# A change to a kernel

A Trainium2 kernel in Tile for eight cores. Each change is traced through the code before it is run; then its result is given, and at the end why.

## The inputs

From the reference program:

~~~python
kernel_name = 'mk_seq_postln_d1_jaxref_r8_36a04b'
_drawn_inputs = setup_float32
def setup_float32(seed: int=0):
    np.random.seed(seed)
    _w = jnp.asarray
    def _L0_attn_setup():
        import jax, jax.numpy as jnp
        import numpy as np
        B, S, D_IN = (2, 256, 128)
        D_OUT, H, WINDOW = (128, 16, 64)
        HD = D_OUT // H
        key = jax.random.key(0)
        k1, k2, k3, k4 = jax.random.split(key, 4)
        scale_in = 1.0 / np.sqrt(D_IN)
        scale_out = 1.0 / np.sqrt(D_OUT)
        return {'x': jax.random.normal(k1, (B, S, D_IN), dtype=jnp.float32), 'w_qkv': jax.random.normal(k2, (3 * D_OUT, D_IN), dtype=jnp.float32) * scale_in, 'w_out': jax.random.normal(k3, (D_OUT, D_OUT), dtype=jnp.float32) * scale_out, 'b_out': jax.random.normal(k4, (D_OUT,), dtype=jnp.float32) * scale_out}
    _L0_attn_in = _L0_attn_setup()
    def _L0_ffn_setup():
        import jax, jax.numpy as jnp
        import numpy as np
        B, S, H = (2, 128, 128)
        DFF = 256
        E = 8
        TOPK = 2
        def _expert_ffn(x, w1, b1, w2, b2, wg, bg, w3, b3):
            x1 = jnp.einsum('bsh,hf->bsf', x, w1) + b1
            x2 = jnp.einsum('bsh,hf->bsf', x, w2) + b2
            z = x1 * x2
            s = jax.nn.silu(jnp.einsum('bsf,fg->bsg', z, wg) + bg)
            return jnp.einsum('bsg,gh->bsh', s, w3) + b3
        key = jax.random.key(0)
        ks = jax.random.split(key, 12)
        sc = 0.02
        return {'x': jax.random.normal(ks[0], (B, S, H), jnp.float32), 'gate_w': jax.random.normal(ks[1], (H, E), jnp.float32) * sc, 'gate_b': jnp.zeros((E,), jnp.float32), 'w1': jax.random.normal(ks[2], (E, H, DFF), jnp.float32) * sc, 'b1': jnp.zeros((E, DFF), jnp.float32), 'w2': jax.random.normal(ks[3], (E, H, DFF), jnp.float32) * sc, 'b2': jnp.zeros((E, DFF), jnp.float32), 'wg': jax.random.normal(ks[4], (E, DFF, DFF), jnp.float32) * sc, 'bg': jnp.zeros((E, DFF), jnp.float32), 'w3': jax.random.normal(ks[5], (E, DFF, H), jnp.float32) * sc, 'b3': jnp.zeros((E, H), jnp.float32)}
    _L0_ffn_in = _L0_ffn_setup()
    _d = {'L0_attn_x': _L0_attn_in['x'], 'L0_attn_w_qkv': _L0_attn_in['w_qkv'], 'L0_attn_w_out': _L0_attn_in['w_out'], 'L0_attn_b_out': _L0_attn_in['b_out'], 'L0_ffn_gate_w': _L0_ffn_in['gate_w'], 'L0_ffn_gate_b': _L0_ffn_in['gate_b'], 'L0_ffn_w1': _L0_ffn_in['w1'], 'L0_ffn_b1': _L0_ffn_in['b1'], 'L0_ffn_w2': _L0_ffn_in['w2'], 'L0_ffn_b2': _L0_ffn_in['b2'], 'L0_ffn_wg': _L0_ffn_in['wg'], 'L0_ffn_bg': _L0_ffn_in['bg'], 'L0_ffn_w3': _L0_ffn_in['w3'], 'L0_ffn_b3': _L0_ffn_in['b3']}
    _x0 = _d['L0_attn_x']
    _d['L0_attn_x'] = jax.random.normal(jax.random.fold_in(jax.random.key(0), 1), (4, 512, 128), dtype=_x0.dtype)
    del _x0
    return _d
def setup_float32(seed=0):
    import zlib
    import numpy as np
    out = dict(_drawn_inputs(seed))
    spreads = {'L0_ffn_gate_b': (0.0, 0.1),
     'L0_ffn_b1': (0.0, 0.8),
     'L0_ffn_b2': (0.0, 0.8),
     'L0_ffn_bg': (0.0, 0.7),
     'L0_ffn_b3': (0.0, 0.8)}
    factors = {'L0_ffn_w1': 8.0, 'L0_ffn_w2': 8.0, 'L0_ffn_wg': 8.0, 'L0_ffn_w3': 4.668}
    for name, (base, spread) in spreads.items():
        noise = np.random.default_rng([zlib.crc32(name.encode()), seed]).standard_normal(out[name].shape)
        drawn = base * np.exp(spread * noise) if base else spread * noise
        out[name] = jnp.asarray(drawn.astype(out[name].dtype))
    for name, factor in factors.items():
        out[name] = (out[name] * factor).astype(out[name].dtype)
    return out
def setup_inputs():
    return {k: jnp.asarray(v).astype(jnp.bfloat16) for k, v in setup_float32(0).items()}
~~~

## The kernel

This version passes the check below.

~~~python
import numpy as np
import ml_dtypes
from concourse import bass, mybir
BF = mybir.dt.bfloat16
F32 = mybir.dt.float32
ACT = mybir.ActivationFunctionType
ALU = mybir.AluOpType
ET = mybir.EngineType
AX = mybir.AxisListType
NEG = -1.0e30
E = 8
def input_shard_spec():
    return {"L0_attn_x": (("core_a", "core_b"), None, None)}
def _constants():
    p = np.arange(128)
    ident = np.eye(128, dtype=np.float32)
    onehot = (p[:, None] % 32 == p[None, :] % 32).astype(np.float32)
    headsel = ((p[:, None] // 8) % 4 == np.arange(4)[None, :]).astype(np.float32)
    negsel = -((p[:, None] % 32) == np.arange(8)[None, :]).astype(np.float32)
    q = (p % 32)[:, None]
    j = np.arange(128)[None, :]
    gen_t = [np.where((j > 32 * qq + q) & (j <= 32 * qq + q + 64), 0.0, NEG) for qq in range(2)]
    common = np.concatenate([ident, onehot, headsel, negsel] + gen_t, axis=1)
    by_parity = []
    for par in range(2):
        cols = []
        k = np.arange(96)[None, :]
        for b in range(4):
            ok = (k > q) & (k <= q + 64)
            if par == 0:
                ok = ok & (32 * b - 64 + k >= 0)
            cols.append(np.where(ok, 0.0, NEG))
        for qq in range(2):
            ok = (j > 32 * qq + q) & (j <= 32 * qq + q + 64)
            if par == 0:
                ok = ok & (j >= 64)
            cols.append(np.where(ok, 0.0, NEG))
        by_parity.append(np.concatenate(cols, axis=1))
    return common.astype(ml_dtypes.bfloat16), np.stack(by_parity).astype(ml_dtypes.bfloat16)
def kernel(tc, ins, outs):
    nc = tc.nc
    out = outs[0]
    x = ins["L0_attn_x"]
    common_np, parity_np = _constants()
    common_d = nc.inline_tensor(common_np, name="attn_common")
    parity_d = nc.inline_tensor(parity_np, name="attn_parity")
    pid = nc.sync.partition_id()
    par = nc.sync.snap(pid & 1)
    with tc.sbuf_pool(name="sb", bufs=1) as sb, tc.sbuf_pool(name="wk", bufs=3) as wk, \
            tc.psum_pool(name="pa", bufs=4) as pa, tc.psum_pool(name="pb", bufs=4) as pb, \
            tc.manual_schedule(engines={ET.PE, ET.Activation, ET.DVE, ET.Pool}):
        def bank_a(dtype=F32, n=512):
            return pa.tile([128, n], dtype, name="psa", tag="psa")
        def bank_b(dtype=F32, n=512):
            return pb.tile([128, n], dtype, name="psb", tag="psb")
        def hi(ap):
            n = ap.shape[-1]
            return ap.bitcast(BF)[:, 1:2 * n:2]
        x_sb = sb.tile([128, 2, 128], BF, name="x_sb")
        halo = sb.tile([64, 128], BF, name="halo")
        cst = sb.tile([128, common_np.shape[1]], BF, name="cst")
        pcst = sb.tile([128, 640], BF, name="pcst")
        wqkv = sb.tile([128, 3, 128], BF, name="wqkv")
        wout = sb.tile([128, 128], BF, name="wout")
        bout = sb.tile([1, 128], BF, name="bout")
        brow = sb.tile([32, 128], BF, name="brow")
        bgrow = sb.tile([8, 256], BF, name="bgrow")
        gw = sb.tile([128, 8], BF, name="gw")
        gb = sb.tile([1, 8], BF, name="gb")
        b3 = sb.tile([8, 128], BF, name="b3")
        w1 = sb.tile([128, E, 256], BF, name="w1")
        w2 = sb.tile([128, E, 256], BF, name="w2")
        wg = sb.tile([128, E, 2, 256], BF, name="wg")
        w3 = sb.tile([128, E, 2, 128], BF, name="w3")
        nc.scalar.dma_start(out=wqkv[:], in_=ins["L0_attn_w_qkv"][:, :].rearrange("(t p) i -> p t i", p=128))
        nc.scalar.dma_start(out=cst[:], in_=common_d[:, :])
        nc.sync.dma_start(out=x_sb[:], in_=x[0, bass.ds(par * 256, 256), :].rearrange("(p c) f -> p c f", c=2))
        nc.sync.dma_start(out=halo[:], in_=x[0, 192:256, :])
        nc.sync.dma_start(out=pcst[:], in_=parity_d[bass.ds(par, 1), :, :].rearrange("o p f -> p (o f)"))
        nc.sync.dma_start(out=wout[:], in_=ins["L0_attn_w_out"][:, :])
        nc.sync.dma_start(out=bout[:], in_=ins["L0_attn_b_out"][:].unsqueeze(0))
        nc.sync.dma_start(out=brow[0:16, :], in_=ins["L0_ffn_b1"][:, :].rearrange("e (c p) -> (e c) p", c=2))
        nc.sync.dma_start(out=brow[16:32, :], in_=ins["L0_ffn_b2"][:, :].rearrange("e (c p) -> (e c) p", c=2))
        nc.sync.dma_start(out=bgrow[:], in_=ins["L0_ffn_bg"][:, :])
        nc.sync.dma_start(out=gw[:], in_=ins["L0_ffn_gate_w"][:, :])
        nc.sync.dma_start(out=gb[:], in_=ins["L0_ffn_gate_b"][:].unsqueeze(0))
        nc.sync.dma_start(out=b3[:], in_=ins["L0_ffn_b3"][:, :])
        for h in range(2):
            s = slice(4 * h, 4 * h + 4)
            nc.sync.dma_start(out=w1[:, s, :], in_=ins["L0_ffn_w1"][s, :, :].rearrange("e h f -> h e f"))
            nc.sync.dma_start(out=w2[:, s, :], in_=ins["L0_ffn_w2"][s, :, :].rearrange("e h f -> h e f"))
            nc.sync.dma_start(out=wg[:, s, :, :], in_=ins["L0_ffn_wg"][s, :, :].rearrange("e (k p) g -> p e k g", k=2))
            nc.sync.dma_start(out=w3[:, s, :, :], in_=ins["L0_ffn_w3"][s, :, :].rearrange("e (p k) h -> p e k h", k=2))
        ident = cst[:, 0:128]
        onehot = cst[:, 128:256]
        headsel = cst[:, 256:260]
        negsel = cst[:, 260:268]
        mask_t = cst[:, 268:524]
        mask_s0 = pcst[:, 0:384]
        mask_t0 = pcst[:, 384:640]
        ones = sb.tile([1, 128], BF, name="ones")
        nhalf = sb.tile([128, 2], F32, name="nhalf")
        m = sb.tile([128, 2, 2, 128], BF, name="m")
        zero = sb.tile([128, 512], BF, name="zero")
        identf = sb.tile([128, 128], F32, name="identf")
        gwf = sb.tile([128, 8], F32, name="gwf")
        K32 = sb.tile([128, 320], F32, name="K32")
        Kl = sb.tile([128, 320], BF, name="Kl")
        Q32 = sb.tile([128, 8, 4, 32], F32, name="Q32")
        Ql = sb.tile([128, 8, 4, 32], BF, name="Ql")
        V32 = sb.tile([128, 4, 4, 33], F32, name="V32")
        Vl = sb.tile([128, 4, 4, 32], BF, name="Vl")
        Kh = hi(K32[:])
        Qh = hi(Q32[:].rearrange("p a b c -> p (a b c)")).rearrange("p (a b c) -> p a b c", a=8, b=4)
        Vh = hi(V32[:].rearrange("p a b c -> p (a b c)")).rearrange("p (a b c) -> p a b c", a=4, b=4)
        nc.vector.memset(zero[:], 0.0)
        nc.gpsimd.memset(m[:].rearrange("p a b c -> p (a b c)"), 0.0)
        nc.gpsimd.memset(V32[:, :, :, 32:33], 1.0)
        nc.gpsimd.memset(ones[:], 1.0)
        nc.gpsimd.memset(nhalf[:], -0.5)
        warm = sb.tile([128, 1], F32, name="warm")
        nc.scalar.activation(out=warm[:], in_=nhalf[:, 0:1], func=ACT.Exp)
        d_ps = bank_b()
        for _ in range(6):
            nc.tensor.matmul(d_ps[:], lhsT=zero[:, 0:128], rhs=zero[:], start=True, stop=True)
        wT = sb.tile([128, 3, 128], BF, name="wT")
        woT = sb.tile([128, 128], BF, name="woT")
        woP = sb.tile([128, 128], BF, name="woP")
        xT = sb.tile([128, 320], BF, name="xT")
        t_ps = bank_a(BF, 384)
        for t in range(3):
            nc.tensor.transpose(t_ps[:, t * 128:(t + 1) * 128], wqkv[:, t, :], ident)
        nc.scalar.copy(wT[:].rearrange("p a b -> p (a b)"), t_ps[:])
        x_ps = bank_a(BF, 320)
        for c in range(2):
            nc.tensor.transpose(x_ps[:, 64 + c * 128:64 + (c + 1) * 128], x_sb[:, c, :], ident)
        nc.tensor.transpose(x_ps[:, 0:64], halo[:], ident[0:64, 0:64])
        nc.vector.tensor_copy(xT[:, 64:320].rearrange("h (p c) -> h c p", c=2),
                              x_ps[:, 64:320].rearrange("h (c p) -> h c p", c=2))
        nc.scalar.copy(xT[:, 0:64], x_ps[:, 0:64])
        for _ in range(6):
            nc.tensor.matmul(d_ps[:, 0:128], lhsT=zero[:, 0:128], rhs=zero[:, 0:128], start=True, stop=True)
        rg = [slice(32 * g, 32 * g + 32) for g in range(4)]
        flat = lambda ap: ap.rearrange("p a b c -> p (a b c)")
        q_ps = bank_b()
        nc.tensor.matmul(q_ps[:, 0:256], lhsT=wT[:, 0, :], rhs=xT[:, 64:320], start=True, stop=True)
        k_ps = bank_b()
        nc.tensor.matmul(k_ps[:, 0:320], lhsT=wT[:, 1, :], rhs=xT[:], start=True, stop=True)
        nc.scalar.copy(K32[:], k_ps[:, 0:320])
        nc.gpsimd.tensor_tensor(out=Kl[:], in0=K32[:], in1=Kh, op=ALU.subtract)
        def expand_q(H):
            b4 = slice(4 * H, 4 * H + 4)
            nc.vector.tensor_tensor(
                out=Q32[:, b4, :, :],
                in0=q_ps[:, 128 * H:128 * H + 128].rearrange("p (b q) -> p b q", b=4).unsqueeze(2).broadcast_to([128, 4, 4, 32]),
                in1=headsel.unsqueeze(1).unsqueeze(3).broadcast_to([128, 4, 4, 32]),
                op=ALU.mult)
            nc.gpsimd.tensor_tensor(out=flat(Ql[:, b4, :, :]), in0=flat(Q32[:, b4, :, :]), in1=flat(Qh[:, b4, :, :]),
                                    op=ALU.subtract)
        SP, ST, PV = {}, {}, {}
        def scores_mask(H, gs):
            for g in gs:
                SP[H, g] = bank_a()
            for g in gs:
                r = rg[g]
                mk = mask_s0[r, :] if H == 0 else mask_s0[r, 192:288].unsqueeze(1).broadcast_to([32, 4, 96])
                nc.tensor.matmul(SP[H, g][:, 0:384], lhsT=onehot[r, :], rhs=mk, start=True, stop=False)
        def scores(H, gs):
            for b in range(4):
                blk = 4 * H + b
                for g in gs:
                    r = rg[g]
                    nc.tensor.matmul(SP[H, g][:, 96 * b:96 * b + 96], lhsT=flat(Qh[r, blk:blk + 1, :, :]),
                                     rhs=Kh[r, 32 * blk:32 * blk + 96], start=False, stop=(b == 3))
        def rowmax(H, g):
            nc.vector.tensor_reduce(out=m[:, H, g // 2, 32 * g:32 * g + 4],
                                    in_=SP[H, g][:, 0:384].rearrange("p (b k) -> p b k", b=4),
                                    axis=AX.X, op=ALU.max)
        mT = sb.tile([128, 2, 128], BF, name="mT")
        def max_t(H, pr, where, at):
            m_ps = where[:, at:at + 64].bitcast(BF)
            nc.tensor.transpose(m_ps, m[:, H, pr, :], ident)
            rows = slice(64 * pr, 64 * pr + 64)
            nc.scalar.copy(mT[rows, H, :], m_ps[rows, :])
        P32 = sb.tile([128, 2, 4, 512], F32, name="P32")
        Pl = sb.tile([128, 2, 4, 512], BF, name="Pl")
        def scores_t(H, gs, kk, qq_, first=False):
            if first:
                for g in gs:
                    ST[H, g] = bank_b()
            for b in range(2):
                B = 2 * H + b
                kw = slice(64 * B, 64 * B + 128)
                for g in gs:
                    r = rg[g]
                    nc.tensor.matmul(ST[H, g][:, 256 * b:256 * b + 256], lhsT=kk[r, kw],
                                     rhs=flat(qq_[r, 2 * B:2 * B + 2, :, :]), start=(b == 0 and first), stop=False)
        def mask_scores_t(H, gs):
            for b in range(2):
                mt = mask_t0 if 2 * H + b == 0 else mask_t
                for qq in range(2):
                    for g in gs:
                        r = rg[g]
                        nc.tensor.matmul(ST[H, g][:, 256 * b + 128 * qq:256 * b + 128 * qq + 128],
                                         lhsT=mt[r, 128 * qq:128 * qq + 128], rhs=onehot[r, :], start=False, stop=False)
        def sub_max(H, gs):
            for b in range(2):
                for qq in range(2):
                    for g in gs:
                        r = rg[g]
                        nc.tensor.matmul(ST[H, g][:, 256 * b + 128 * qq:256 * b + 128 * qq + 128],
                                         lhsT=negsel[r, 2 * b + qq:2 * b + qq + 1].broadcast_to([32, 128]), rhs=mT[r, H, :],
                                         start=False, stop=(b == 1 and qq == 1))
        def exps(H, g):
            nc.scalar.activation(out=P32[:, H, g, :], in_=ST[H, g][:], func=ACT.Exp, scale=float(1.0 / np.sqrt(8.0)))
        def plo(H, g, eng):
            eng.tensor_tensor(out=Pl[:, H, g, :], in0=P32[:, H, g, :], in1=hi(P32[:, H, g, :]), op=ALU.subtract)
        Cc = sb.tile([128, 8, 4, 8], F32, name="Cc")
        rd = sb.tile([128, 4, 8], F32, name="rd")
        ctxT = sb.tile([128, 256], F32, name="ctxT")
        ctxl = sb.tile([128, 256], BF, name="ctxl")
        ctxh = hi(ctxT[:])
        def pv_hi(H, gs):
            for g in gs:
                for b in range(2):
                    B = 2 * H + b
                    if g == 0:
                        PV[H, b] = bank_a()
                    for qq in range(2):
                        k = qq * 4 + g
                        ph = hi(P32[:, H, g, :])[:, 256 * b + 128 * qq:256 * b + 128 * qq + 128]
                        nc.tensor.matmul(PV[H, b][:, 33 * k:33 * k + 33], lhsT=ph, rhs=Vh[:, B, g, :], start=(k == 0), stop=False)
                        nc.tensor.matmul(PV[H, b][:, 33 * k:33 * k + 32], lhsT=ph, rhs=Vl[:, B, g, :], start=False, stop=False)
        def pv_lo(H, gs):
            for g in gs:
                for b in range(2):
                    for qq in range(2):
                        k = qq * 4 + g
                        nc.tensor.matmul(PV[H, b][:, 33 * k:33 * k + 33],
                                         lhsT=Pl[:, H, g, 256 * b + 128 * qq:256 * b + 128 * qq + 128],
                                         rhs=Vh[:, 2 * H + b, g, :], start=False, stop=(g == 3 and qq == 1))
        def ctx(H, by_act):
            pvv = [PV[H, b][:, 0:264].rearrange("p (k d) -> p k d", k=8) for b in range(2)]
            for b in range(2):
                B = 2 * H + b
                for h in range(by_act):
                    nc.scalar.copy(Cc[rg[h], 2 * B:2 * B + 2, :, :].rearrange("p a g d -> p (a g) d"),
                                   pvv[b][rg[h], :, 8 * h:8 * h + 8])
                nc.vector.reciprocal(rd[:, B, :].unsqueeze(2), pvv[b][:, :, 32:33])
                for h in range(by_act, 4):
                    r = rg[h]
                    nc.vector.tensor_tensor(
                        out=Cc[r, 2 * B:2 * B + 2, :, :].rearrange("p a g d -> p (a g) d"),
                        in0=pvv[b][r, :, 8 * h:8 * h + 8], in1=rd[r, B, :].unsqueeze(2).broadcast_to([32, 8, 8]), op=ALU.mult)
            if by_act:
                n = 32 * by_act
                cc_ = Cc[0:n, 4 * H:4 * H + 4, :, :].rearrange("p a g d -> p (a g) d")
                rr = rd[0:n, 2 * H:2 * H + 2, :].rearrange("p a k -> p (a k)").unsqueeze(2).broadcast_to([n, 16, 8])
                nc.vector.tensor_tensor(out=cc_, in0=cc_, in1=rr, op=ALU.mult)
            half = slice(128 * H, 128 * H + 128)
            nc.vector.transpose(ctxT[:, half], Cc[:, 4 * H:4 * H + 4, :, :].rearrange("p a g d -> p (a g d)"))
            nc.vector.tensor_tensor(out=ctxl[:, half], in0=ctxT[:, half], in1=ctxh[:, half], op=ALU.subtract)
        ALL, LO, HI = range(4), range(0, 2), range(2, 4)
        scores_mask(0, ALL)
        expand_q(0)
        v_ps = bank_b()
        for B in range(4):
            nc.tensor.matmul(v_ps[:, B * 128:(B + 1) * 128], lhsT=xT[:, 64 * B:64 * B + 128], rhs=wT[:, 2, :],
                             start=True, stop=True)
        nc.scalar.copy(V32[:, :, :, 0:32], v_ps[:].rearrange("p (b g d) -> p b g d", b=4, g=4))
        scores(0, ALL)
        expand_q(1)
        nc.gpsimd.tensor_tensor(out=Vl[:], in0=V32[:, :, :, 0:32], in1=Vh[:, :, :, 0:32], op=ALU.subtract)
        scores_t(0, ALL, Kh, Qh, first=True)
        mask_scores_t(0, ALL)
        scores_t(0, ALL, Kl, Qh)
        rowmax(0, 0)
        rowmax(0, 1)
        max_t(0, 0, SP[0, 1], 448)
        scores_t(0, ALL, Kh, Ql)
        scores_mask(1, LO)
        scores(1, LO)
        sub_max(0, LO)
        exps(0, 0)
        rowmax(0, 2)
        rowmax(0, 3)
        max_t(0, 1, SP[0, 3], 448)
        sub_max(0, HI)
        exps(0, 1)
        scores_mask(1, HI)
        scores(1, HI)
        rowmax(1, 0)
        rowmax(1, 1)
        exps(0, 2)
        scores_t(1, LO, Kh, Qh, first=True)
        mask_scores_t(1, LO)
        scores_t(1, LO, Kl, Qh)
        scores_t(1, LO, Kh, Ql)
        max_t(1, 0, SP[1, 1], 448)
        sub_max(1, LO)
        exps(0, 3)
        plo(0, 0, nc.gpsimd)
        rowmax(1, 2)
        rowmax(1, 3)
        exps(1, 0)
        scores_t(1, HI, Kh, Qh, first=True)
        mask_scores_t(1, HI)
        scores_t(1, HI, Kl, Qh)
        scores_t(1, HI, Kh, Ql)
        max_t(1, 1, SP[1, 3], 448)
        sub_max(1, HI)
        exps(1, 1)
        plo(0, 1, nc.gpsimd)
        plo(0, 2, nc.vector)
        plo(0, 3, nc.vector)
        pv_hi(0, ALL)
        pv_lo(0, ALL)
        plo(1, 0, nc.vector)
        exps(1, 2)
        exps(1, 3)
        plo(1, 1, nc.gpsimd)
        bias = sb.tile([128, 48], F32, name="bias")
        wo_ps = bank_b(BF, 176)
        nc.gpsimd.tensor_copy(woP[:].rearrange("p (h g d) -> p h g d", h=4, g=4),
                              wout[:].rearrange("p (g h d) -> p h g d", h=4, g=4))
        nc.gpsimd.tensor_copy(identf[:], ident)
        nc.gpsimd.tensor_copy(gwf[:], gw[:])
        pv_hi(1, ALL)
        ctx(0, 4)
        plo(1, 2, nc.vector)
        plo(1, 3, nc.vector)
        nc.tensor.transpose(wo_ps[:, 0:128], woP[:], ident)
        nc.tensor.transpose(wo_ps[:, 128:160], brow[:], ident[0:32, 0:32])
        for c in range(2):
            nc.tensor.transpose(wo_ps[:, 160 + 8 * c:168 + 8 * c], bgrow[:, c:256:2], ident[0:8, 0:8])
        nc.scalar.copy(woT[:], wo_ps[:, 0:128])
        nc.scalar.copy(bias[:], wo_ps[:, 128:176])
        pv_lo(1, ALL)
        ctx(1, 2)
        warm2 = sb.tile([128, 1], F32, name="warm2")
        nc.scalar.activation(out=warm2[:], in_=nhalf[:, 0:1], func=ACT.Silu)
        def layernorm(src, dst):
            st = wk.tile([128, 2, 6], F32, name="st")
            mv = wk.tile([128, 2, 2], F32, name="mv")
            rs = wk.tile([128, 2], F32, name="rs")
            ve = wk.tile([128, 2], F32, name="ve")
            for c in range(2):
                nc.vector.bn_stats(st[:, c, :], src[:, c, :])
            for c in range(2):
                nc.vector.bn_aggr(mv[:, c, :], st[:, c, :])
            nc.vector.tensor_scalar(out=ve[:], in0=mv[:, :, 1], scalar1=1e-5, scalar2=None, op0=ALU.add)
            nc.gpsimd.tensor_tensor(out=rs[:], in0=ve[:], in1=nhalf[:], op=ALU.pow)
            for c in range(2):
                nc.vector.tensor_scalar(out=dst[:, c, :], in0=src[:, c, :], scalar1=mv[:, c, 0:1],
                                        scalar2=rs[:, c:c + 1], op0=ALU.subtract, op1=ALU.mult)
        r_ps = bank_b()
        for c in range(2):
            o = r_ps[:, 128 * c:128 * c + 128]
            nc.tensor.matmul(o, lhsT=xT[:, 64 + c:320:2], rhs=ident, start=(c == 0), stop=False)
            nc.tensor.matmul(o, lhsT=ones[:], rhs=bout[:], start=False, stop=False)
        for c in range(2):
            o = r_ps[:, 128 * c:128 * c + 128]
            nc.tensor.matmul(o, lhsT=ctxh[:, c:256:2], rhs=woT[:], start=False, stop=False)
        for c in range(2):
            o = r_ps[:, 128 * c:128 * c + 128]
            nc.tensor.matmul(o, lhsT=ctxl[:, c:256:2], rhs=woT[:], start=False, stop=(c == 1))
        x1 = sb.tile([128, 2, 128], F32, name="x1")
        layernorm(r_ps[:, 0:256].rearrange("p (c f) -> p c f", c=2), x1)
        x1T = sb.tile([128, 256], BF, name="x1T")
        x1Tf = sb.tile([128, 256], F32, name="x1Tf")
        x1_ps = bank_b()
        for c in range(2):
            nc.tensor.transpose(x1_ps[:, 128 * c:128 * c + 128], x1[:, c, :], identf[:])
        nc.vector.tensor_copy(x1T[:], x1_ps[:, 0:256])
        nc.scalar.copy(x1Tf[:], x1_ps[:, 0:256])
        we = sb.tile([128, 2, 8], F32, name="we")
        acc = sb.tile([128, 2, 128], F32, name="acc")
        P1, P2, A1, Z, HP, S, Y = {}, {}, {}, {}, {}, {}, {}
        def up(e):
            P1[e], P2[e] = bank_a(), bank_a()
            for f in range(2):
                nc.tensor.matmul(P1[e][:, 256 * f:256 * f + 256], lhsT=w1[:, e, 128 * f:128 * f + 128], rhs=x1T[:], start=True, stop=True)
                nc.tensor.matmul(P2[e][:, 256 * f:256 * f + 256], lhsT=w2[:, e, 128 * f:128 * f + 128], rhs=x1T[:], start=True, stop=True)
        def up_bias(e):
            A1[e] = wk.tile([128, 2, 256], BF, name="a1")
            for f in range(2):
                nc.scalar.activation(out=A1[e][:, f, :], in_=P1[e][:, 256 * f:256 * f + 256], func=ACT.Identity,
                                     bias=bias[:, 2 * e + f:2 * e + f + 1])
        def prod(e):
            Z[e] = wk.tile([128, 2, 256], BF, name="z")
            for f in range(2):
                nc.vector.scalar_tensor_tensor(out=Z[e][:, f, :], in0=P2[e][:, 256 * f:256 * f + 256],
                                               scalar=bias[:, 16 + 2 * e + f:16 + 2 * e + f + 1], in1=A1[e][:, f, :],
                                               op0=ALU.add, op1=ALU.mult)
        def mid(e):
            HP[e] = bank_b()
            for gc in range(2):
                for k in range(2):
                    nc.tensor.matmul(HP[e][:, 256 * gc:256 * gc + 256], lhsT=wg[:, e, k, gc:256:2], rhs=Z[e][:, k, :],
                                     start=(k == 0), stop=(k == 1))
        def silu(e):
            S[e] = wk.tile([128, 2, 256], BF, name="s")
            for gc in range(2):
                nc.scalar.activation(out=S[e][:, gc, :], in_=HP[e][:, 256 * gc:256 * gc + 256], func=ACT.Silu,
                                     bias=bias[:, 32 + 8 * gc + e:33 + 8 * gc + e])
        def down(e):
            Y[e] = bank_b()
            for c in range(2):
                for gc in range(2):
                    nc.tensor.matmul(Y[e][:, 128 * c:128 * c + 128], lhsT=S[e][:, gc, 128 * c:128 * c + 128], rhs=w3[:, e, gc, :],
                                     start=(gc == 0), stop=(gc == 1))
        def combine(e):
            for c in range(2):
                nc.vector.scalar_tensor_tensor(out=acc[:, c, :], in0=Y[e][:, 128 * c:128 * c + 128],
                                               scalar=we[:, c, e:e + 1], in1=acc[:, c, :], op0=ALU.mult, op1=ALU.add)
        up(0)
        up_bias(0)
        prod(0)
        g_ps = bank_b()
        for c in range(2):
            nc.tensor.matmul(g_ps[:, 8 * c:8 * c + 8], lhsT=x1Tf[:, 128 * c:128 * c + 128], rhs=gwf[:], start=True, stop=False)
            nc.tensor.matmul(g_ps[:, 8 * c:8 * c + 8], lhsT=ones[:], rhs=gb[:], start=False, stop=True)
        up(1)
        up_bias(1)
        lg = sb.tile([128, 2, 8], F32, name="lg")
        nc.vector.tensor_copy(lg[:].rearrange("p c e -> p (c e)"), g_ps[:, 0:16])
        mx = sb.tile([128, 2, 8], F32, name="mx")
        for c in range(2):
            nc.vector.max(out=mx[:, c, :], in_=lg[:, c, :])
        df = sb.tile([128, 2], F32, name="df")
        nc.vector.tensor_tensor(out=df[:], in0=mx[:, :, 0], in1=mx[:, :, 1], op=ALU.subtract)
        th = sb.tile([128, 2], F32, name="th")
        nc.scalar.activation(out=th[:], in_=df[:], func=ACT.Tanh, scale=0.5)
        mid(0)
        silu(0)
        prod(1)
        ge = sb.tile([128, 2, 8], F32, name="ge")
        nc.vector.tensor_tensor(out=ge[:], in0=lg[:], in1=mx[:, :, 1:2].broadcast_to([128, 2, 8]), op=ALU.is_ge)
        nc.vector.tensor_tensor(out=we[:], in0=lg[:], in1=mx[:, :, 0:1].broadcast_to([128, 2, 8]), op=ALU.is_equal)
        p2 = sb.tile([128, 2], F32, name="p2")
        nc.vector.tensor_scalar(out=p2[:], in0=th[:], scalar1=-0.5, scalar2=0.5, op0=ALU.mult, op1=ALU.add)
        nc.vector.tensor_tensor(out=ge[:], in0=ge[:], in1=p2[:].unsqueeze(2).broadcast_to([128, 2, 8]), op=ALU.mult)
        nc.vector.tensor_tensor(out=we[:], in0=we[:], in1=th[:].unsqueeze(2).broadcast_to([128, 2, 8]), op=ALU.mult)
        nc.vector.tensor_tensor(out=we[:], in0=we[:], in1=ge[:], op=ALU.add)
        web = sb.tile([128, 2, 8], BF, name="web")
        nc.vector.tensor_copy(web[:], we[:])
        weT = sb.tile([8, 256], BF, name="weT")
        for e in range(E):
            if e + 2 < E:
                up(e + 2)
                up_bias(e + 2)
            if e + 1 < E:
                mid(e + 1)
                silu(e + 1)
            if e + 2 < E:
                prod(e + 2)
            if e == 0:
                w_ps = bank_b(BF, 256)
                for c in range(2):
                    nc.tensor.transpose(w_ps[0:8, 128 * c:128 * c + 128], web[:, c, :], ident)
                nc.vector.tensor_copy(weT[:], w_ps[0:8, :])
                a_ps = bank_b()
                for c in range(2):
                    nc.tensor.matmul(a_ps[:, 128 * c:128 * c + 128], lhsT=weT[:, 128 * c:128 * c + 128], rhs=b3[:], start=True, stop=True)
                nc.vector.tensor_tensor(out=acc[:].rearrange("p c f -> p (c f)"), in0=a_ps[:, 0:256],
                                        in1=x1[:].rearrange("p c f -> p (c f)"), op=ALU.add)
            down(e)
            combine(e)
        y = sb.tile([128, 2, 128], BF, name="y")
        layernorm(acc, y)
        every = sb.tile([128, 8, 2, 128], BF, name="every")
        with tc.collective(replica_groups=[list(range(8))], shared_outs=[every[:]], sems=1) as cc:
            (recv,) = cc.sems
            inc = cc.remote_dma_broadcast_einops(every[:].rearrange("p r c f -> p r (c f)"), y[:].rearrange("p c f -> p (c f)"),
                                                 remote_sem=recv, repeat="R p f -> S p R f")
            cc.wait_inc(recv, inc, acquire=[every[:]])
        nc.sync.dma_start(out=out[:, :, :].flatten().rearrange("(r p f) -> p r f", r=8, p=128),
                          in_=every[:].rearrange("p r c f -> p r (c f)"))
~~~

## The check

Each version is built for the chip and then run in the instruction-level simulator with its race detector on. The run must end, and the outputs must be finite and agree with the reference within bounds. A version can fail by a data race, a semaphore race, a deadlock, NaN or inf, wrong values, a read of memory that it has not written, or a refusal by the build. The simulator fills memory that was never written with NaN and refuses most reads of bytes that still belong to an earlier tile. Tile gives a tile its slot at its first write; tiles of one tag take their slots in the order in which the code first writes them, while other ready work may be reordered; a deadlock over slots is found when the kernel is built.

## Change 1, to the kernel above

~~~diff
--- before.py
+++ after.py
@@ -16,7 +16,7 @@
     ident = np.eye(128, dtype=np.float32)
     onehot = (p[:, None] % 32 == p[None, :] % 32).astype(np.float32)
     headsel = ((p[:, None] // 8) % 4 == np.arange(4)[None, :]).astype(np.float32)
-    negsel = -((p[:, None] % 32) == np.arange(8)[None, :]).astype(np.float32)
+    negsel = -((p[:, None] % 32) == np.arange(16)[None, :]).astype(np.float32)
     q = (p % 32)[:, None]
     j = np.arange(128)[None, :]
     gen_t = [np.where((j > 32 * qq + q) & (j <= 32 * qq + q + 64), 0.0, NEG) for qq in range(2)]
@@ -94,13 +94,13 @@
         ident = cst[:, 0:128]
         onehot = cst[:, 128:256]
         headsel = cst[:, 256:260]
-        negsel = cst[:, 260:268]
-        mask_t = cst[:, 268:524]
+        negsel = cst[:, 260:276]
+        mask_t = cst[:, 276:532]
         mask_s0 = pcst[:, 0:384]
         mask_t0 = pcst[:, 384:640]
         ones = sb.tile([1, 128], BF, name="ones")
         nhalf = sb.tile([128, 2], F32, name="nhalf")
-        m = sb.tile([128, 2, 2, 128], BF, name="m")
+        m = sb.tile([128, 2, 2, 32], BF, name="m")
         zero = sb.tile([128, 512], BF, name="zero")
         identf = sb.tile([128, 128], F32, name="identf")
         gwf = sb.tile([128, 8], F32, name="gwf")
@@ -173,15 +173,12 @@
                     nc.tensor.matmul(SP[H, g][:, 96 * b:96 * b + 96], lhsT=flat(Qh[r, blk:blk + 1, :, :]),
                                      rhs=Kh[r, 32 * blk:32 * blk + 96], start=False, stop=(b == 3))
         def rowmax(H, g):
-            nc.vector.tensor_reduce(out=m[:, H, g // 2, 32 * g:32 * g + 4],
+            nc.vector.tensor_reduce(out=m[:, H, g // 2, 4 * g:4 * g + 4],
                                     in_=SP[H, g][:, 0:384].rearrange("p (b k) -> p b k", b=4),
                                     axis=AX.X, op=ALU.max)
-        mT = sb.tile([128, 2, 128], BF, name="mT")
-        def max_t(H, pr, where, at):
-            m_ps = where[:, at:at + 64].bitcast(BF)
-            nc.tensor.transpose(m_ps, m[:, H, pr, :], ident)
-            rows = slice(64 * pr, 64 * pr + 64)
-            nc.scalar.copy(mT[rows, H, :], m_ps[rows, :])
+        mT = sb.tile([128, 2, 2, 32], BF, name="mT")
+        def max_t(H, pr):
+            nc.vector.transpose(mT[:, H, pr, :], m[:, H, pr, :])
         P32 = sb.tile([128, 2, 4, 512], F32, name="P32")
         Pl = sb.tile([128, 2, 4, 512], BF, name="Pl")
         def scores_t(H, gs, kk, qq_, first=False):
@@ -204,13 +201,16 @@
                         nc.tensor.matmul(ST[H, g][:, 256 * b + 128 * qq:256 * b + 128 * qq + 128],
                                          lhsT=mt[r, 128 * qq:128 * qq + 128], rhs=onehot[r, :], start=False, stop=False)
         def sub_max(H, gs):
-            for b in range(2):
-                for qq in range(2):
-                    for g in gs:
-                        r = rg[g]
-                        nc.tensor.matmul(ST[H, g][:, 256 * b + 128 * qq:256 * b + 128 * qq + 128],
-                                         lhsT=negsel[r, 2 * b + qq:2 * b + qq + 1].broadcast_to([32, 128]), rhs=mT[r, H, :],
-                                         start=False, stop=(b == 1 and qq == 1))
+            n = len(gs)
+            for blk in range(4):
+                for rot in range(n):
+                    for h in range(4):
+                        g = gs[(h + rot) % n]
+                        r = rg[h]
+                        j = 4 * g + blk
+                        c0 = 128 * blk + 32 * h
+                        nc.tensor.matmul(ST[H, g][:, c0:c0 + 32], lhsT=negsel[r, j:j + 1].broadcast_to([32, 128]),
+                                         rhs=mT[r, H, g // 2, :], start=False, stop=(blk == 3 and rot == n - 1))
         def exps(H, g):
             nc.scalar.activation(out=P32[:, H, g, :], in_=ST[H, g][:], func=ACT.Exp, scale=float(1.0 / np.sqrt(8.0)))
         def plo(H, g, eng):
@@ -276,38 +276,38 @@
         scores_t(0, ALL, Kl, Qh)
         rowmax(0, 0)
         rowmax(0, 1)
-        max_t(0, 0, SP[0, 1], 448)
-        scores_t(0, ALL, Kh, Ql)
+        max_t(0, 0)
         scores_mask(1, LO)
         scores(1, LO)
+        scores_t(0, ALL, Kh, Ql)
         sub_max(0, LO)
         exps(0, 0)
         rowmax(0, 2)
         rowmax(0, 3)
-        max_t(0, 1, SP[0, 3], 448)
+        max_t(0, 1)
+        scores_mask(1, HI)
+        scores(1, HI)
         sub_max(0, HI)
         exps(0, 1)
-        scores_mask(1, HI)
-        scores(1, HI)
         rowmax(1, 0)
         rowmax(1, 1)
+        max_t(1, 0)
         exps(0, 2)
         scores_t(1, LO, Kh, Qh, first=True)
         mask_scores_t(1, LO)
         scores_t(1, LO, Kl, Qh)
         scores_t(1, LO, Kh, Ql)
-        max_t(1, 0, SP[1, 1], 448)
         sub_max(1, LO)
         exps(0, 3)
         plo(0, 0, nc.gpsimd)
         rowmax(1, 2)
         rowmax(1, 3)
+        max_t(1, 1)
         exps(1, 0)
         scores_t(1, HI, Kh, Qh, first=True)
         mask_scores_t(1, HI)
         scores_t(1, HI, Kl, Qh)
         scores_t(1, HI, Kh, Ql)
-        max_t(1, 1, SP[1, 3], 448)
         sub_max(1, HI)
         exps(1, 1)
         plo(0, 1, nc.gpsimd)
~~~

### Trace

1. The diff in order.
 - `negsel` grows from 8 to 16 columns, widening the constant `cst`.
 - The slices become `negsel = cst[:, 260:276]` and `mask_t = cst[:, 276:532]`.
 - `m` becomes [128, 2, 2, 32] in SBUF.
 - `rowmax` writes columns `4 * g:4 * g + 4` of `m`.
 - `mT` becomes [128, 2, 2, 32]. `max_t` loses its PE transpose, its use of the SP banks and its ScalarE copy; it is one VectorE transpose.
 - `sub_max` runs over `blk`, `rot` and `h`, with row group `rg[h]`, bank `ST[H, g]` and 32 output columns.
 - The schedule moves `max_t`, `scores_mask(1, ..)`, `scores(1, ..)` and `scores_t(0, ALL, Kh, Ql)`.

2. Constant widths: 128 + 128 + 4 + 16 + 2*128 = 532. `cst` takes `common_np.shape[1]`, so it is 532 wide. The slices end at 128, 256, 260, 276 and 532. They match.

3. Are the bytes of `m` and `mT` all written before they are read? The Pool `memset` covers `m` in its rearranged whole. `rowmax` with g = 0 writes columns 0..3 of pair 0, g = 1 writes 4..7 of pair 0, g = 2 writes 8..11 of pair 1 and g = 3 writes 12..15 of pair 1. The remaining columns hold zero. The transpose writes all 32 columns of `mT[:, H, pr, :]` on 128 partitions. Each `sub_max` reads pair `g // 2`, whose `max_t` is written earlier in the code. No unwritten byte is read.

4. Does the block transpose supply the right numbers? `scores` uses `lhsT=flat(Qh[r, blk:blk + 1, :, :])`, so partition 32h + q of `SP[H, g]` is head h, query q. Hence m[32h+q, H, pr, 4g+b] is the maximum for block b. The Trainium skill's VectorE page says that the VectorE transpose works on separate 32x32 blocks. That gives mT[32h+j, H, pr, q] = m[32h+q, H, pr, j]. Source and destination are bf16 in SBUF, 32 columns per quadrant, so the blocks are whole.

5. The subtraction by hand for H = 0, g = 1, blk = 2, h = 3: j = 4*1 + 2 = 6, c0 = 256 + 96 = 352, rows 96..127. The column `negsel[96:128, 6]` is -1 only at row 102, and `mT[102, 0, 0, q]` is m[96+q, 0, 0, 6], the maximum for g = 1, block 2. The output columns 352..383 are block 2, head 3, since `scores_t` takes `rhs=flat(qq_[r, 2 * B:2 * B + 2, :, :])`, ordered block, head, query. First case: g = 0, blk = 0, h = 0 gives j = 0, c0 = 0. Last case: g = 3, blk = 3, h = 3 gives j = 15, c0 = 480, ending at 512. The arithmetic is correct and stays inside 16 columns and one 2 KiB bank.

6. Is every (g, h) covered once? `gs` is a range of two, so n = 2. With rot = 0 and LO, h = 0, 1, 2, 3 gives g = 0, 1, 0, 1; with rot = 1 it gives 1, 0, 1, 0. Over four blocks each bank gets 16 pieces of 32 columns, so all 512 columns are subtracted once.

7. Flags: the only `start=True` on an ST bank stays in `scores_t` with `first`, at b = 0. The subtractions accumulate onto set bits. `stop` is now true on two matmuls per bank; the skill's PSUM page says that `last_mm` has no observable effect. The sums are not cut off by it.

8. Do the moved calls deadlock over slots? `pa` has four banks. `SP[1, 0]` and `SP[1, 1]` need two of the first four SP tiles, whose last readers are `rowmax(0, 0)` and `rowmax(0, 1)`, both earlier; the PE transposes into those banks are gone. `SP[1, 2]` and `SP[1, 3]` follow `rowmax(0, 2)` and `rowmax(0, 3)`. On `pb`, `ST[1, 0]` and `ST[1, 1]` follow `exps(0, 0)` and `exps(0, 1)`, each after its `sub_max`. For these slots PE waits only on VectorE and ScalarE work that stands earlier in the code, and that work waits on earlier PE work. There is no cycle. The ScalarE copy that was removed carried only the PSUM-to-`mT` edge; VectorE now produces `mT` itself, and Tile tracks that read.

9. Which array rows write into which bank? Before the change, `sub_max` used `r = rg[g]` with `ST[H, g]`: rows 0..31 always wrote bank g = 0, rows 32..63 always bank g = 1, and so on. `scores`, `scores_mask`, `scores_t` and `mask_scores_t` keep that pairing. Now `r = rg[h]` is independent of g. The first trip, LO, blk = 0, rot = 0, issues:
 - h = 0: rows 0..31 into `ST[0, 0]`, columns 0..31;
 - h = 1: rows 32..63 into `ST[0, 1]`, columns 32..63;
 - h = 2: rows 64..95 into `ST[0, 0]`, columns 64..95;
 - h = 3: rows 96..127 into `ST[0, 1]`, columns 96..127.
 Then rot = 1, h = 0 sends rows 0..31 into `ST[0, 1]`, immediately behind the row 96..127 write to that same bank. All outputs cover 128 partitions, hence all four quadrants. The middle trip blk = 2 and the last blk = 3 repeat the pattern, for HI and for H = 1 too.

10. Does anything order those pairs? They are all TensorE matmuls in one queue with disjoint columns. The skill's PSUM page says that different row tiles cannot access the same bank at the same time and that software must synchronise them. It measured an error at four or more fp32 columns per matmul; here there are 32. The TensorE page says that matmuls on distinct row groups run concurrently, starting about 4 ns apart. Tile gives two TensorE instructions queue order only, which is not enough across row tiles. The rotation would keep four successive matmuls on four banks only with n = 4; with n = 2 a bank recurs two matmuls later, or at once across a `rot` boundary. No wait stands between them, so the suspicion remains a conflict.

11. Do neighbours add to it? The last `scores_t(0, ALL, Kh, Ql)` writes `ST[0, 3]` from rows 96..127 while `sub_max(0, LO)` begins on `ST[0, 0]` with rows 0..31; `ST[0, 0]` was last written by rows 0..31 four matmuls earlier, so this boundary is mild. The conflict is inside `sub_max`.

12. Weighing: values, shapes, slots and initialisation close. The fault left is several row tiles of TensorE writing one PSUM bank with nothing but queue order between them, in every `sub_max` call. The forecast is a PSUM bank conflict, reported as a race. The remaining doubt is whether the simulator's detector counts two writes of the one engine.

Verdict before the run: it fails with a data race (chance of passing: 27 in 100).

### Result

The version failed with a data race.

~~~text
concourse.bass_interp.WorkerRaceCondition: Worker process crashed during simulation: 1 (exit code 1), 2 (exit code 1), 3 (exit code 1), 4 (exit code 1), 5 (exit code 1), 6 (exit code 1), 7 (exit code 1), 8 (exit code 1)
Worker 1 raised bass_rust.PsumBankConflict: PSUM bank conflict (core 0): PE WRITE(psb_242) and the earlier PE WRITE(psb_242) both use PSUM bank 4, partitions 0-31, and nothing orders them: the earlier instruction is PE instruction #190 and engine PE is only synchronized with PE instructions through #84. PSUM collision: two Tensor Engine matmuls from different row tiles (stationary operands at SBUF partitions 0 and 64, tiling mode 32x128) write the same PSUM bank quadrant (partitions 0-127 and 0-127) without ordering. The PE array runs different row tiles of one tiling mode concurrently; on trn [cut]
Prior Instruction I-301 :  PE Matmult wait:S[DVE_88]>=7 out=[dt.float32@psb_242_set:[[512, 128], [1, 32]]] in=[dt.bfloat16@mT_200_set:[[128, 32], [1, 32]], dt.bfloat16@cst_112_set+260:[[532, 32], [0, 128]]] start_tensor_calc=False stop_tensor_calc=False tile_size=(32, 128) tile_position=(0, 0) ldweights=False  layer=timed_kernel
Current Instruction I-303 :  PE Matmult out=[dt.float32@psb_242_set+64:[[512, 128], [1, 32]]] in=[dt.bfloat16@mT_200_set+8192:[[128, 32], [1, 32]], dt.bfloat16@cst_112_set+34308:[[532, 32], [0, 128]]] start_tensor_calc=False stop_tensor_calc=False tile_size=(32, 128) tile_position=(64, 0) ldweights=False  layer=timed_kernel
Prior Instruction Traceback:
File "kernel.py", line 283, in kernel
sub_max(0, LO)
File "kernel.py", line 212, in sub_max
nc.tensor.matmul(ST[H, g][:, c0:c0 + 32], lhsT=negsel[r, j:j + 1].broadcast_to([32, 128]),
~~~

## Trying a fix

Steps 9 and 10 found it. `psb_242` is `ST[0, 0]`: I-301 is blk 0, rot 0, h 0, and I-303, at +64, is h 2. Their stationary operands start at partitions 0 and 64. Contracting all 128 rows gives every `sub_max` write one row tile.

~~~diff
--- before.py
+++ after.py
@@ -17,5 +17,5 @@
     onehot = (p[:, None] % 32 == p[None, :] % 32).astype(np.float32)
     headsel = ((p[:, None] // 8) % 4 == np.arange(4)[None, :]).astype(np.float32)
-    negsel = -((p[:, None] % 32) == np.arange(16)[None, :]).astype(np.float32)
+    negsel = -np.eye(128, dtype=np.float32)
     q = (p % 32)[:, None]
     j = np.arange(128)[None, :]
@@ -95,6 +95,6 @@
         onehot = cst[:, 128:256]
         headsel = cst[:, 256:260]
-        negsel = cst[:, 260:276]
-        mask_t = cst[:, 276:532]
+        negsel = cst[:, 260:388]
+        mask_t = cst[:, 388:644]
         mask_s0 = pcst[:, 0:384]
         mask_t0 = pcst[:, 384:640]
@@ -207,9 +207,8 @@
                     for h in range(4):
                         g = gs[(h + rot) % n]
-                        r = rg[h]
-                        j = 4 * g + blk
+                        j = 32 * h + 4 * g + blk
                         c0 = 128 * blk + 32 * h
-                        nc.tensor.matmul(ST[H, g][:, c0:c0 + 32], lhsT=negsel[r, j:j + 1].broadcast_to([32, 128]),
-                                         rhs=mT[r, H, g // 2, :], start=False, stop=(blk == 3 and rot == n - 1))
+                        nc.tensor.matmul(ST[H, g][:, c0:c0 + 32], lhsT=negsel[:, j:j + 1].broadcast_to([128, 128]),
+                                         rhs=mT[:, H, g // 2, :], start=False, stop=(blk == 3 and rot == n - 1))
         def exps(H, g):
             nc.scalar.activation(out=P32[:, H, g, :], in_=ST[H, g][:], func=ACT.Exp, scale=float(1.0 / np.sqrt(8.0)))
~~~

Each subtraction uses all 128 rows; column 32h + 4g + blk of the negative identity picks one `mT` row, so the values stay and the other finite rows add zero. The largest column is 111, and `cst` is 128 + 128 + 4 + 128 + 256 = 644 wide. The doubt is the boundary with `scores_t`, whose 32-row tile wrote the same bank; the message limits the conflict to one tiling mode, so a pass is likelier. Chance of passing: 82 in 100.

The patched version stopped with an error in the simulator.

~~~text
concourse.bass_interp.WorkerFailure: Worker process crashed during simulation: 1 (exit code 1), 2 (exit code 1), 3 (exit code 1), 4 (exit code 1), 5 (exit code 1), 6 (exit code 1), 7 (exit code 1), 8 (exit code 1)
Worker 1 raised RuntimeError: I-331: start=False matmul into psb_243 outside an open accumulation group in that PSUM bank (none started, already stopped, or the data belongs to another group): missing start=True?
(The other workers' errors are in this exception's `raised`, and on stderr.)
~~~

### A second try, on top of the first

The first fault is gone: no bank conflict stops this run, and another fault that it hid now shows. If numbering is unchanged, `sub_max(0, LO)` issues 32 matmuls, I-301 to I-332. I-331 is then the 31st, index 30: blk 3, rot 1, h 2. There g = (2 + 1) % 2 = 1, so `psb_243` is `ST[0, 1]`. Two instructions earlier, h 0 wrote that same bank with `stop=(blk == 3 and rot == n - 1)` already true, closing its group. This flag comes from change 1; step 7 saw two stops per bank but passed them. The next pair, h 1 and h 3, repeats the slip on `ST[0, 0]`, and so does every other `sub_max` call. Each bank needs one stop, on its last matmul. With n = 2, adding `h >= 4 - n` leaves h 2 for the second bank and h 3 for the first.

~~~diff
--- before.py
+++ after.py
@@ -210,5 +210,6 @@
                         c0 = 128 * blk + 32 * h
                         nc.tensor.matmul(ST[H, g][:, c0:c0 + 32], lhsT=negsel[:, j:j + 1].broadcast_to([128, 128]),
-                                         rhs=mT[:, H, g // 2, :], start=False, stop=(blk == 3 and rot == n - 1))
+                                         rhs=mT[:, H, g // 2, :], start=False,
+                                         stop=(blk == 3 and rot == n - 1 and h >= 4 - n))
         def exps(H, g):
             nc.scalar.activation(out=P32[:, H, g, :], in_=ST[H, g][:], func=ACT.Exp, scale=float(1.0 / np.sqrt(8.0)))
~~~

Every call now stops each of its two banks once, after the bank's sixteenth piece, and nothing accumulates there afterwards. No address or value changes. The run got past the first 128-row writes behind the 32-row `scores_t` writes without a conflict, which eases the earlier doubt. What remains is a fault later in the kernel, since execution stopped inside the first `sub_max`; the stages behind the last `sub_max` keep their old form, so a pass is likely. Chance of passing: 92 in 100.

The patched version passed the check.

The patch cures both faults: `sub_max` writes from one row tile, and each bank's group stops once. The pass also bears out the picked rows and the boundary with `scores_t`; nothing was run on a chip. It gives up the 32-row tiles of `sub_max` and widens `negsel` from 16 to 128 columns, but keeps the VectorE transpose and the new order of calls. The second try changed only the stop condition; no run had it without the first try's 128-row form.

## Why change 1 failed

The rule that decides the first fault is in the Trainium skill's PSUM page: different row tiles of one tiling mode may not write one bank at the same time, and software must order them. Tile gives two TensorE instructions queue order only. Before the change `r = rg[g]` in `sub_max` gave each ST bank a single row group, which protected these lines.

The second fault is the early stop. In the simulator, each of these matmuls with `start=False` needs an open accumulation group in its bank, and here a stop closes the group, even where later pieces go to other columns. Before the change the one stop per bank stood at b = 1, qq = 1, on the bank's last matmul. By the PSUM page's account of `last_mm`, a chip would not cut the sums off there.

A chip is likely to raise the collision too (not run): the PSUM page measured error 1004 for such writes at four or more fp32 columns, and these have 32.

The trace in hindsight. Steps 9 and 10 decided the first result: they named the pair h = 0 and h = 2 on `ST[0, 0]` and found nothing ordering them.

Step 11 is too narrow in "The conflict is inside `sub_max`". It compared only the first `sub_max` matmul with `scores_t`. At h = 2, rows 64..95 write `ST[0, 0]`, which `scores_t(0, ALL, Kh, Ql)` wrote from rows 0..31 six matmuls earlier, again with only queue order between them.

Step 7 counted the two stops per bank but judged them only by what a chip does with `last_mm`. The simulator refuses one of these matmuls with `start=False` after a stop in its bank with no new start between, so a second fault stood behind the first, and step 12 did not count it.

Step 12's doubt, whether the detector counts two writes of one engine, is settled: it does. The patched version passed with the same block transpose, the same `m` layout, the same output columns and the same order of calls, which bears out steps 4, 6 and 8.

To carry over. When a change alters which row group feeds a TensorE matmul, list for each PSUM bank and 32-partition quadrant the row tiles that write it in succession. Where two writes of one tiling mode come from different row tiles, require a wait or an explicit drain between them; disjoint columns and queue order do not suffice. In the same list, check that the stop stands on the last matmul of the bank's group.
